# A change to a kernel

A Trainium2 kernel in raw Bass. Each change is traced through the code before it is run; then its result is given, and at the end why.

## The inputs

From the reference program:

~~~python
kernel_name = 'mk_cond_seq_d4_seqx_r4_e9a80c'
~~~

The reference program's inputs, by name, type and shape:

~~~text
x: float32 [4, 512, 288]
cond_1152: float32 [4, 288]
L0_cond_w_adaln: float32 [288, 1728]
L0_cond_b_adaln: float32 [1728]
L0_cond_w_qkv: float32 [288, 864]
L0_cond_b_qkv: float32 [864]
L0_cond_w_proj: float32 [288, 288]
L0_cond_b_proj: float32 [288]
L0_cond_w_gate: float32 [288, 4]
L0_cond_w1: float32 [4, 288, 1152]
L0_cond_b1: float32 [4, 1152]
L0_cond_w2: float32 [4, 1152, 288]
L0_cond_b2: float32 [4, 288]
L1_cond_W_qkv: float32 [288, 864]
L1_cond_b_qkv: float32 [864]
L1_cond_W_proj: float32 [288, 288]
L1_cond_b_proj: float32 [288]
L1_cond_W_fc1: float32 [288, 1152]
L1_cond_b_fc1: float32 [1152]
L1_cond_W_fc2: float32 [1152, 288]
L1_cond_b_fc2: float32 [288]
L1_cond_W_ada: float32 [288, 1728]
L1_cond_b_ada: float32 [1728]
L2_cond_P: float32 [288, 64]
L2_cond_W: float32 [2016, 288]
L2_cond_b: float32 [2016]
L3_cond_ln1_w: float32 [288]
L3_cond_ln1_b: float32 [288]
L3_cond_wq: float32 [288, 288]
L3_cond_wk: float32 [288, 288]
L3_cond_wv: float32 [288, 288]
L3_cond_wo: float32 [288, 288]
L3_cond_wo_b: float32 [288]
L3_cond_ln2_w: float32 [288]
L3_cond_ln2_b: float32 [288]
L3_cond_fc1_w: float32 [288, 1152]
L3_cond_fc1_b: float32 [1152]
L3_cond_fc2_w: float32 [1152, 288]
L3_cond_fc2_b: float32 [288]
L3_cond_ada_w: float32 [288, 1728]
L3_cond_ada_b: float32 [1728]
~~~

## The kernel

This version passes the check below. Parts that the changes do not touch are left out, as marked.

~~~python
from contextlib import ExitStack
import numpy as np
import concourse.bass as bass
from concourse import mybir
ALU = mybir.AluOpType
ACT = mybir.ActivationFunctionType
AX = mybir.AxisListType
F32 = mybir.dt.float32
F32R = mybir.dt.float32r
I32 = mybir.dt.int32
B, N, C = 4, 512, 288
NH = 16
HD = C // NH
HID = 4 * C
NE = 4
RD = 64
P = 128
TT = N // P
KC = 3
CW = C // KC
REP = 4
CR = C - 2 * P
# ... lines 23 to 25 left out
HG = 4
NG = NH // HG
HT = P // HD
QT = -(-2 * NH // HT)
QR = [HD * min(HT, 2 * NH - HT * i) for i in range(QT)]
NU = TT * HG
SCALE = float(HD) ** -0.5
DOUBLINGS = 14
TAYLOR = 6
EPS = [1e-6, 1e-6, 1e-5]
NL = 3
MOD = 6 * C
COL_LN = QT
COL_FC = COL_LN + 4 * KC
NCOL = COL_FC + NE * NJ
LN_STEPS = 20
HH_START, HH_FWD, HH_BWD = 4, 27, 7
# ... lines 43 to 56 stand in the diff
    out = []
    for kind, arg in work.get((kt, place), []):
        if kind == "P" and g and not nxt:
            continue
        if kind == "R" and g + arg >= NG and not nxt:
            continue
        if kind in ("on", "ob") and g == 0 and not prev:
            continue
        if kind[:3] in ("T1", "LN1") and not nxt:
            continue
        if kind[:3] in ("pj", "T2", "LN2", "lg", "lt", "top") and not prev:
            continue
        if kind in ("lg", "lt", "top2") and not moe:
            continue
        out.append((kind, arg))
    return out
def walk(tile, others, pv):
    for g in range(NG):
        for kt in range(TT):
            tile(g, kt, (0, 1))
            others(g, kt, "A")
            tile(g, kt, (2, 3))
            others(g, kt, "B")
            pv(g, kt)
            others(g, kt, "C")
def banks_of_other_work():
    table = {}
    n = 0
    for g in range(NG):
        for kt in range(TT):
            for place in "ABC":
# ... lines 88 to 97 stand in the diff
    eng.wait_ge(sem, value)
    eng.sem_inc(passed, 1)
def kernel_body(nc, a, out):
    modd = nc.dram_tensor("mod_rows", [NL, B, MOD], F32).ap()
    qkd = nc.dram_tensor("qk_rows", [2 * NH, HD, 2, N], F32).ap()
    vd = nc.dram_tensor("skew_rows", [B, RD * RD], F32).ap()
    with ExitStack() as ctx:
        base = [nc.sbuf_base + 31 & ~31]
        def put(name, shape, dt, at):
            size = 4 * int(np.prod(shape[1:]))
            assert at + size <= nc.sbuf_usable_end, (name, at + size)
# ... lines 109 to 116 left out
        wqraw, _ = put("wqraw", [P, KC, 3 * C], F32, base[0])
# ... lines 118 to 124 left out
        onesr = keep("onesr", [2, CR], F32R)
# ... lines 126 to 128 left out
        lgT, _ = put("lgT", [NE, N], F32, base[0])
        tmpx, _ = put("tmpx", [P, C], F32, base[0])
        xn = keep("xn", [P, TT, KC * P])
        hTh = keep("hTh", [P, KC, N], F32R)
        wqt, _ = put("wqt", [P, 3 * C], F32R, base[0])
        hTraw, _ = put("hTraw", [P, KC, N], F32, base[0])
        hTl = keep("hTl", [P, KC, N], F32R)
        stats = keep("stats", [P, TT, 6])
        mv = keep("mv", [P, TT, 2])
# ... lines 138 to 140 left out
        mx = keep("mx", [P, NG, TT, HG])
        nm = keep("nm", [P, NG, TT, 2 * HG], F32R)
        oc = keep("oc", [P, N])
        rsm = keep("rsm", [P, TT, HG])
        rbc = keep("rbc", [P, TT, HG, 32])
        selden = keep("selden", [P, HG])
        nmT = keep("nmT", [2 * HG, N], F32R)
# ... lines 148 to 161 left out
        qs, at = put("qs", [P, NH, N], F32R, region)
        ks, at = put("ks", [P, NH, N], F32R, at)
        oT, at = put("oT", [P, NG, N], F32, at)
        pT, at = put("pT", [P, 2 * HG, N], F32, at)
# ... lines 166 to 180 left out
        assert at <= shared
# ... lines 182 to 184 left out
        xc, at = put("xc", [P, TT, C], F32, at)
        xT, at = put("xT", [CW, KC, N], F32, at)
        assert at <= shared
# ... lines 188 to 196 left out
        assert at <= nc.sbuf_usable_end
        ps = ctx.enter_context(nc.psum_tensor("ps", [P, 8, N], F32))
        def bank(i):
            return ps[:, i, :]
        names = """ld_const ld_x ld_cond ld_wf0 ld_wf1 ld_ada0 ld_ada1 ld_skew ld_gate ld_w ld_p silu_done
            skew_mm skew_out skew_stored0 skew_stored1 sk_tr sk_dve ex_mm ex_ev mod_mm mod_cp mod_rep mod_stored mod_tr md_step
            ln1_step ln2_step xn1_ready xn2_ready xc1_ready xc2_ready tr1_done tr2_done h1_ready h2_ready
            h1r_done h1h_done wq_hi wq_ready qk_mm hi_done lo_done qk_st stack_ld0 stack_ld1 stack_ld2 stack_ld3 ones_ld
            v_mm v_ready max_mm mx_done nh_done nm_ready nm_tr nmT_ready nm_ld0 nm_ld1 st_mm exp_done pv_done
# ... lines 206 to 211 left out
        S = {n: ctx.enter_context(nc.semaphore(n)) for n in names}
        block = ctx.enter_context(nc.Block())
        @block.sync
        def _(sp):
# ... lines 216 to 241 left out
            for l in range(NL):
# ... lines 243 to 255 left out
                sp.dma_start(ks[4 * HD:4 * HD + 2, :, :].rearrange("r h (t n) -> r (h t) n", n=CR).bitcast(F32),
                             onesr[:, :].bitcast(F32).unsqueeze(1).to_broadcast([2, NH * N // CR, CR])).then_inc(S["ones_ld"], 16)
# ... lines 258 to 266 left out
                def stack(i, g):
# ... lines 268 to 270 left out
                    wait_alone(sp, S["pv_done"], i * NU + (TT * g + TT), S["sp_passed"])
                    for to, o, parts in ((qs, 0, (0, 0, 1, 1)), (ks, HG, (0, 1, 0, 1))):
                        for row, part in enumerate(parts):
                            sp.dma_start(to[HD * row:HD * row + HD, HG * g:HG * g + HG, :].bitcast(F32),
                                         qkd[2 * HG * g + o:2 * HG * g + o + HG, :, part, :].rearrange("h d n -> d h n")).then_inc(S[f"stack_ld{g}"], 16)
                def maxima(G, g):
                    sp.wait_ge(S["nmT_ready"], G + 1)
                    for row in range(2):
                        sp.dma_start(qs[4 * HD + row:4 * HD + row + 1, HG * g:HG * g + HG, :].bitcast(F32),
                                     nmT[HG * row:HG * row + HG, :].bitcast(F32)).then_inc(S[f"nm_ld{g % 2}"], 16)
# ... lines 281 to 316 left out
        def _(pool):
# ... lines 318 to 332 left out
                def step(ins):
                    n[0] += 1
                    ins.then_inc(S["hh_step"], 1)
                    wait_alone(pool, S["hh_step"], j * HH_FWD + (HH_START + n[0]), S["pool_passed"])
# ... lines 337 to 365 left out
            with pool.Fori(0, RD) as i:
                j = (RD - 1) - i
                n = [0]
                def step(ins):
                    n[0] += 1
                    ins.then_inc(S["hh_step"], 1)
                    wait_alone(pool, S["hh_step"], i * HH_BWD + (HH_START + RD * HH_FWD + n[0]), S["pool_passed"])
                vj = hV[:, :, bass.ds(j, 1)]
                step(g.tensor_tensor(hp[:, :, :], U[:, :, :], vj.to_broadcast(wide), ALU.mult))
                step(g.tensor_tensor(hp[:, 0, :], hp[:, 0, :], hp[:, 1, :], ALU.add))
                step(g.tensor_tensor(hr[:, 0:RD], hp[:, 0, :], hp[:, 2, :], ALU.add))
                step(g.partition_all_reduce(hR[:, 0:RD], hr[:, 0:RD], CW, RED))
                step(g.tensor_tensor(hr[:, 0:RD], hR[:, 0:RD], hC[:, bass.ds(j, 1)].to_broadcast([CW, RD]), ALU.mult))
                step(g.tensor_tensor(hp[:, :, :], hr[:, 0:RD].unsqueeze(1).to_broadcast(wide), vj.to_broadcast(wide), ALU.mult))
                step(g.tensor_tensor(U[:, :, :], U[:, :, :], hp[:, :, :], ALU.subtract))
                assert n[0] == HH_BWD, n
        @block.tensor
        def _(pe):
            mm, tr = nc.tensor.matmul, nc.tensor.transpose
# ... lines 385 to 389 left out
            for n in range(8):
# ... lines 391 to 394 left out
                for c in range(KC):
                    k = CW + (c == KC - 1)
                    ins = mm(ps[0:B, n % 4, :], silu[0:k, c, :], wf[0:k, (n // 2) % 2, c, (n % 2) * 512:(n % 2) * 512 + 512],
# ... lines 398 to 401 left out
            for l in range(NL):
# ... lines 403 to 405 left out
                for n in range(4):
                    for c in range(KC):
                        k = CW + (c == KC - 1)
                        ins = mm(ps[0:B, 4 + n, 0:MC], silu[0:k, c, :], ada[0:k, l % 2, c, n * MC:(n + 1) * MC],
# ... lines 410 to 426 left out
            def pair_products(to, left, right):
                for h in range(2):
                    for b in range(B):
                        q = (h * B + b) * RD
                        ins = mm(ps[0:RD, to, q:q + RD], left[:, 1 - h, b, :], right[:, h, b, :], start=True, stop=True)
# ... lines 432 to 442 left out
            def attention_work(l, b, prev, nxt):
                G, it = b * NG + B * NG * l, b + B * l
# ... lines 445 to 451 left out
                def qk_tile(i, tile):
                    n = bank_free("P", tile, "lo_done", i * QT + (tile + 1))
                    rows, o = QR[tile], HT * HD * tile
                    for c in range(KC):
                        if tile == 0:
                            pe.wait_ge(S["h1_ready"], i * KC + (c + 1))
                        for k, (w, h) in enumerate(products(c, wqh, wql, hTh, hTl)):
                            ins = mm(ps[0:rows, n, :], w[:, c, o:o + rows], h[:, c, :], start=(c == 0 and k == 0), stop=(c == KC - 1))
                    ins.then_inc(S["qk_mm"], 1)
                def v_tile(t):
                    n = bank_free("V", t, "v_ready", it * TT + (t + 1))
                    for c in range(KC):
                        for k, (w, h) in enumerate(products(c, wqh, wql, hTh, hTl)):
                            ins = mm(ps[:, n, 0:C], h[:, c, t * P:(t + 1) * P], w[:, c, 2 * C:3 * C], start=(c == 0 and k == 0), stop=(c == KC - 1))
                    ins.then_inc(S["v_mm"], 1)
                def turn_maxima(g):
                    n = bank_free("R", g % NG, "nmT_ready", G + (g + 1))
                    pe.wait_ge(S["nm_ready"], G + (g + 1))
                    for qt in range(TT):
                        ins = tr(ps[0:2 * HG, n, qt * P:(qt + 1) * P], nm[:, g % NG, qt, :].bitcast(F32), ident[:, :])
                    ins.then_inc(S["nm_tr"], 1)
                def row_sums(g):
                    n = bank_free("on", g % NG, "rec_done", G + (g + 1))
                    pe.wait_ge(S["oc_done"], G + (g + 2))
                    for qt in range(TT):
                        ins = mm(ps[:, n, qt * HG:(qt + 1) * HG], oc[:, qt * P:(qt + 1) * P], selden[:, :], start=True, stop=True)
                    ins.then_inc(S["on_mm"], 1)
                def turn_reciprocals(g):
                    n = bank_free("ob", g % NG, "oT_ready", G + (g + 2))
                    pe.wait_ge(S["rbc_ready"], G + (g + 1))
                    for qt in range(TT):
                        ins = tr(ps[:, n, qt * P:(qt + 1) * P], rbc[:, qt, :, :].rearrange("p h r -> p (h r)"), ident[:, :])
                    ins.then_inc(S["ob_tr"], 1)
                def turn_layernorm(which, c, i):
                    ready, done, read = (("xn1_ready", "tr1_done", "h1r_done"), ("xn2_ready", "tr2_done", "h2_ready"))[which - 1]
                    n = bank_free(f"T{which}", c, read, i * KC + (c + 1))
                    if c == 0:
                        pe.wait_ge(S[ready], i * TT + TT)
                    if c == KC - 1:
                        pe.wait_ge(S[f"xc{which}_ready"], i + 1)
                    for t in range(TT):
                        ins = tr(ps[:, n, t * P:(t + 1) * P], xn[:, t, c * P:(c + 1) * P], ident[:, :])
                    ins.then_inc(S[done], 1)
                def projection(t, i):
                    n = bank_free("pj", t, "xa_t", i * TT + (t + 1))
                    if t == 0:
                        pe.wait_ge(S["oT_ready"], i * NG + (NG + 1))
                    for g in range(NG):
                        ins = mm(ps[:, n, 0:C], oT[:, g, t * P:(t + 1) * P], wproj[:, g, :], start=(g == 0), stop=(g == NG - 1))
                    ins.then_inc(S["pj_mm"], 1)
                def gate_logits(i, bb):
                    n = bank_free("lg", 0, "lg_cp", i + 1)
                    pe.wait_ge(S["h2_ready"], i * KC + KC)
                    for c in range(KC):
                        ins = mm(ps[0:NE, n, :], wgate[:, c, :], h2T[:, c, bass.ds(bb * N, N)], start=(c == 0), stop=(c == KC - 1))
                    ins.then_inc(S["lg_mm"], 1)
                def turn_logits(i):
                    n = bank_free("lt", 0, "tk_in", i + 1)
                    wait_alone(pe, S["lg_cp"], i + 1, S["pe_passed"])
# ... lines 511 to 525 stand in the diff
                        pe.wait_ge(S[f"nm_ld{g % 2}"], G * 16 + (32 * (g // 2) + 32))
                        pe.wait_ge(S["ones_ld"], 16 * (l + 1))
                    for i in which:
                        h = g * HG + i
                        pe.wait_ge(S["exp_done"], G * NU + (NU * g + kt * HG + i + 1))
                        ins = mm(bank(2 + i % 2), ks[0:4 * HD + 2, h, kt * P:(kt + 1) * P], qs[0:4 * HD + 2, h, :], start=True, stop=True)
                        ins.then_inc(S["st_mm"], 1)
                def value_products(g, kt):
                    pe.wait_ge(S["exp_done"], G * NU + (NU * g + kt * HG + HG + 2))
                    if kt == 0:
                        pe.wait_ge(S["oc_done"], G + (g + 1))
                    if g == 0:
                        pe.wait_ge(S["v_ready"], it * TT + (kt + 1))
                    for i in range(HG):
                        ins = mm(ps[32 * i:32 * i + 32, 4, :], vaug[:, kt, g % NG * HG + i, :], pT[:, kt % 2 * HG + i, :],
                                 start=(kt == 0), stop=(kt == TT - 1), tile_position=(0, 32 * i))
                    ins.then_inc(S["pv_done"], 1)
                def tiles(g, kt, which):
# ... lines 544 to 550 stand in the diff
                            qk_tile(it + (g > 0), arg)
                        elif kind == "R":
                            turn_maxima(g + arg)
                        elif kind == "on":
                            row_sums(g + arg)
                        elif kind == "ob":
                            turn_reciprocals(g + arg)
                        elif kind == "V":
                            v_tile(arg)
                        elif kind == "T1":
                            turn_layernorm(1, arg, it + 1)
                        elif kind == "pj":
                            projection(arg, it - 1)
                        elif kind == "T2":
                            turn_layernorm(2, arg, it - 1)
                        elif kind == "lg":
                            gate_logits(it - 1, b - 1)
                        elif kind == "lt":
# ... lines 569 to 572 left out
                    elif g or prev:
                        value_products(g - 1, TT - 1)
                def all_read():
                    for sem, value in reads.values():
                        pe.wait_ge(S[sem], value)
                def start():
                    for c in range(KC):
                        turn_layernorm(1, c, it)
                    pe.wait_ge(S["wq_ready"], l + 1)
                    for tile in range(QT - 1):
# ... lines 583 to 589 stand in the diff
                    walk(tiles, others, pv)
                    all_read()
                def end():
                    value_products(NG - 1, TT - 1)
                    row_sums(NG - 1)
                    turn_reciprocals(NG - 1)
                    for t in range(TT):
                        projection(t, it)
                    for c in range(KC):
                        turn_layernorm(2, c, it)
# ... lines 600 to 604 left out
            def fc1(p, first, it, j):
                if first and j % NJP == 0:
# ... lines 607 to 609 left out
                for c in range(KC):
                    if j == 0:
                        pe.wait_ge(S["hs_done"], it * KC + (c + 1))
                    for n, (w, h) in enumerate(products(c, w1h, w1l, hh, hl)):
                        ins = mm(bank(j % 3), w[:, c, o:o + P], h[:, c, :], start=(c == 0 and n == 0), stop=(c == KC - 1))
                ins.then_inc(S["fc1_mm"], 1)
            def fc2(p, first, it, j):
                if first and j % NJP == 0:
                    pe.wait_ge(S["w2_ready"], NQ * p + j // NJP + 1)
                pe.wait_ge(S["gl_done"], it * NJ + (j + 4))
                for t in range(TT):
                    if j == 0:
                        pe.wait_ge(S["evac_done"], it * TT + (t + 1))
                    for n, (g, w) in enumerate(((gh, w2h), (gh, w2l), (gl, w2h))):
                        ins = mm(ps[:, 4 + t, 0:C], g[:, j % 3, t * P:(t + 1) * P], w[:, j, :], start=(j == 0 and n == 0),
                                 stop=(j == NJ - 1 and n == 2))
                ins.then_inc(S["fc2_mm"], 1)
            def mlp(p, b, first, prev):
                it = b + B * p
                for j in range(NJ):
                    fc1(p, first, it, j)
                    if j == 1 and prev:
                        fc2(p - first, False, it - 1, NJ - 1)
                    if j >= 2:
                        fc2(p, first, it, j - 2)
                fc2(p, first, it, NJ - 2)
            def rotation():
# ... lines 637 to 641 left out
                for b in range(B):
                    pe.wait_ge(S["evac_done"], 16 * (NE + 1) + TT)
                    ins = mm(ps[0:RD, 4 + b, 0:C], GE[:, b, :], hU[:, :], start=True, stop=True)
                ins.then_inc(S["eu_mm"], 1)
                pe.wait_ge(S["eu_cp"], 1)
                with pe.Fori(0, B) as b:
                    pe.wait_ge(S["xc_done"], b * TT + TT)
                    for c in range(KC):
                        for t in range(TT):
                            ins = tr(ps[0:CW, c, t * P:(t + 1) * P], xc[:, t, c * CW:(c + 1) * CW], ident[:, :])
                        ins.then_inc(S["xt_tr"], 1)
                    for c in range(KC):
                        pe.wait_ge(S["xt_cp"], b * KC + (c + 1))
                        ins = mm(ps[0:RD, 3, :], U[:, c, :], xT[:, c, :], start=(c == 0), stop=(c == KC - 1))
                    ins.then_inc(S["z_mm"], 1)
                    pe.wait_ge(S["z_cp"], b + 1)
                    for t in range(TT):
                        ins = mm(ps[:, 4 + t, 0:C], zT[:, t * P:(t + 1) * P], EUt[:, bass.ds(b, 1), :].rearrange("p a n -> p (a n)"), start=True, stop=True)
# ... lines 660 to 677 left out
        def _(act):
            A = nc.scalar.activation
# ... lines 680 to 684 left out
            A(silu[0:CW, :, :], silu[0:CW, :, :], ACT.Silu).then_inc(S["silu_done"], 1)
            for n in range(8):
# ... lines 687 to 689 left out
                A(vsb[:, n % 2, :], ps[0:B, n % 4, :], ACT.Copy).then_inc(S["skew_out"], 1)
                act.wait_ge(S["skew_out"], n + 1)
                act.dma_start(vd[:, n * 512:(n + 1) * 512], vsb[:, n % 2, :]).then_inc(S[f"skew_stored{n % 2}"], 16)
            for l in range(NL):
# ... lines 694 to 696 left out
                for n in range(4):
                    act.wait_ge(S["mod_mm"], 4 * l + n + 1)
                    A(modsb[:, n * (MOD // 4):(n + 1) * (MOD // 4)], ps[0:B, 4 + n, 0:MOD // 4], ACT.Copy).then_inc(S["mod_cp"], 1)
                act.wait_ge(S["mod_cp"], 4 * l + 4)
                A(modx[:, :, :].rearrange("b s (r c) -> b s r c", c=CR), modsb[:, :].rearrange("b (s c) -> b s c", c=C)[:, :, 2 * P:C].unsqueeze(2)
                  .to_broadcast([B, 6, REP, CR]), ACT.Copy).then_inc(S["mod_rep"], 1)
                act.dma_start(modd[l], modsb[:, :]).then_inc(S["mod_stored"], 16)
            def attention_work(l, b, prev, nxt):
                G, it = b * NG + B * NG * l, b + B * l
                def high_part(i, tile):
                    act.wait_ge(S["qk_mm"], i * QT + (tile + 1))
                    if not (isinstance(i, int) and i == 0 and tile < 2):
                        act.wait_ge(S["qk_st"], i * 16 * QT + 16 * max(0, tile - 1))
                    rows = QR[tile]
                    A(qk[0:rows, tile % 2, 0, :], ps[0:rows, BANK["P", tile], :], ACT.Identity, bias=cols[0:rows, l, tile:tile + 1]).then_inc(S["hi_done"], 1)
                def maxima_out(g):
                    act.wait_ge(S["nm_tr"], G + (g + 1))
                    if not (isinstance(G, int) and G + g == 0):
                        act.wait_ge(S[f"nm_ld{(g - 1) % 2}"], G * 16 + (32 * ((g - 1) // 2) + 32))
                    A(nmT[:, :], ps[0:2 * HG, BANK["R", g % NG], :], ACT.Copy).then_inc(S["nmT_ready"], 1)
                def layernorm_out(which, c, i, bb):
                    act.wait_ge(S[f"tr{which}_done"], i * KC + (c + 1 + 2 * KC * (which == 2)))
                    if which == 1:
                        act.wait_ge(S["v_mm"], i * TT) if not (isinstance(i, int) and i == 0) else None
# ... lines 721 to 723 left out
                    A(dst, ps[:, BANK[f"T{which}", c], :], ACT.Identity, bias=modcol[:, l, 2 * which - 2, c, bass.ds(bb, 1)],
                      scale=modcol[:, l, 2 * which - 1, c, bass.ds(bb, 1)]).then_inc(S[("h1r_done", "h2_ready")[which - 1]], 1)
                def sums_out(g):
                    act.wait_ge(S["pv_done"], G * TT + (TT * (g + 1) + 16))
                    act.wait_ge(S["oT_ready"], G + (g + 1))
                    A(oc[:, :], bank(4), ACT.Copy).then_inc(S["oc_done"], 1)
                def exps(g, kt, which):
                    for i in which:
                        act.wait_ge(S["st_mm"], G * NU + (NU * g + kt * HG + i + 1))
                        act.wait_ge(S["pv_done"], G * TT + (TT * g + kt + 15))
                        A(pT[:, kt % 2 * HG + i, :], bank(2 + i % 2), ACT.Exp, scale=SCALE).then_inc(S["exp_done"], 1)
                def logits_out(i):
                    act.wait_ge(S["lg_mm"], i + 1)
                    A(lgT[:, :], ps[0:NE, BANK["lg", 0], :], ACT.Copy).then_inc(S["lg_cp"], 1)
                def top2_exp(i):
                    act.wait_ge(S["tk_in"], i + 1)
                    A(tk[:, 1, :, :], tk[:, 1, :, :], ACT.Exp).then_inc(S["tk_exp"], 1)
                def others(g, kt, place):
                    for kind, arg in other_work(g, kt, place, prev, nxt, l == 0):
                        if kind == "P":
                            high_part(it + (g > 0), arg)
                        elif kind == "R":
                            maxima_out(g + arg)
                        elif kind == "T1":
                            layernorm_out(1, arg, it + 1, b + 1)
                        elif kind == "T2":
                            layernorm_out(2, arg, it - 1, b - 1)
                        elif kind == "lg":
                            logits_out(it - 1)
                        elif kind == "top2":
# ... lines 754 to 773 left out
            def weights_high(p, k):
# ... lines 775 to 778 left out
                A(w1h[:, :, o], w1raw[:, 0:2, o], ACT.Copy).then_inc(S["hi_w"], 1)
                A(w1t[:, :], w1raw[:, 2, o], ACT.Copy).then_inc(S["hi_w"], 1)
                A(w2h[:, NJP * k:NJP * (k + 1), :], w2raw[:, NJP * k:NJP * (k + 1), :], ACT.Copy).then_inc(S["hi_w"], 1)
            def mlp(l, e, p, b, first, last):
                it = b + B * p
                for j in range(NJ):
                    for k in weights_at(j, first, last):
# ... lines 786 to 790 left out
                    A(gf[:, j % 3, :], bank(j % 3), gelu, bias=bias).then_inc(S["gf_done"], 1)
                    A(gh[:, j % 3, :], bank(j % 3), gelu, bias=bias).then_inc(S["gh_done"], 1)
            for l in range(NL):
                if l == 2:
                    act.wait_ge(S["u_tr"], 1)
                    A(hU[:, :], ps[0:RD, 3, 0:C], ACT.Copy).then_inc(S["u_cp"], 1)
                    act.wait_ge(S["eu_mm"], 1)
                    A(EUt[:, :, :], ps[0:RD, 4:8, 0:C], ACT.Copy).then_inc(S["eu_cp"], 1)
                    with act.Fori(0, B) as b:
                        for c in range(KC):
                            act.wait_ge(S["xt_tr"], b * KC + (KC + c + 1))
                            A(xT[:, c, :], ps[0:CW, c, :], ACT.Copy).then_inc(S["xt_cp"], 1)
                        act.wait_ge(S["z_mm"], b + 1)
                        A(zT[:, :], ps[0:RD, 3, :], ACT.Copy).then_inc(S["z_cp"], 1)
                act.wait_ge(S["md_step"], 18 * (l + 1))
                act.wait_ge(S["ld_w"], 48 * (l + 1))
                A(wqh[:, :, :], wqraw[:, 0:2, :], ACT.Copy).then_inc(S["wq_hi"], 1)
                A(wqt[:, :], wqraw[:, 2, :], ACT.Copy).then_inc(S["wq_hi"], 1)
# ... lines 809 to 825 left out
        def _(dve):
# ... lines 827 to 833 left out
            for l in range(NL):
                dve.wait_ge(S["mod_tr"], l + 1)
                tp = ps[:, 0, 0:4 * KC * B].rearrange("p (s c b) -> p s c b", s=4, c=KC)
                for s in (0, 2):
                    for c in range(KC):
                        lnw = cols[:, l, COL_LN + 3 * s + c:COL_LN + 3 * s + c + 1]
                        lnb = cols[:, l, COL_LN + 3 * s + KC + c:COL_LN + 3 * s + KC + c + 1]
                        V.tensor_scalar(modcol[:, l, s + 1, c, :], tp[:, s + 1, c, :], 1.0, lnw, ALU.add, ALU.mult).then_inc(S["md_step"], 1)
                        V.tensor_scalar(stats[:, 0, 0:B], tp[:, s + 1, c, :], 1.0, lnb, ALU.add, ALU.mult).then_inc(S["md_step"], 1)
                        k = (l * 2 + s // 2) * KC + c
                        dve.wait_ge(S["md_step"], 3 * k + 2)
                        V.tensor_tensor(modcol[:, l, s, c, :], stats[:, 0, 0:B], tp[:, s, c, :], ALU.add).then_inc(S["md_step"], 1)
# ... lines 846 to 849 left out
            V.tensor_tensor(skew[:, :, :], skew[:, :, :], vt, ALU.subtract).then_inc(S["sk_dve"], 1)
            dve.wait_ge(S["sk_dve"], 1)
            for h in range(2):
                V.tensor_scalar(sx[:, h, :, :], skew[:, :, :], (1 - 2 * h) * 2.0 ** -DOUBLINGS, None, ALU.mult).then_inc(S["sk_dve"], 1)
# ... lines 854 to 856 left out
            V.scalar_tensor_tensor(out=flat(ey[:, 0]), in0=flat(sx[:, :, :, :]), scalar=1.0 / TAYLOR, in1=flat(eye8[:, :, :, :]),
                                   op0=ALU.mult, op1=ALU.add).then_inc(S["ex_ev"], 1)
            for i in range(TAYLOR - 1):
                k = TAYLOR - 1 - i
                dve.wait_ge(S["ex_mm"], i + 1)
                if k > 1:
                    V.scalar_tensor_tensor(out=flat(ey[:, (i + 1) % 2]), in0=ps[0:RD, 2 + i % 2, :], scalar=1.0 / k,
                                           in1=flat(eye8[:, :, :, :]), op0=ALU.mult, op1=ALU.add).then_inc(S["ex_ev"], 1)
                else:
                    V.tensor_copy(flat(ey[:, (i + 1) % 2]), ps[0:RD, 2 + i % 2, :]).then_inc(S["ex_ev"], 1)
            with dve.Fori(0, DOUBLINGS // 2) as i:
                for u in range(2):
                    dve.wait_ge(S["ex_mm"], i * 2 + (TAYLOR + u))
                    dve.wait_ge(S["ex_ev"], i * 2 + (TAYLOR + u))
                    q = (TAYLOR - 1 + u) % 2
                    V.scalar_tensor_tensor(out=flat(ey[:, 1 - q]), in0=flat(ey[:, q]), scalar=2.0, in1=ps[0:RD, 2 + q, :],
                                           op0=ALU.mult, op1=ALU.add).then_inc(S["ex_ev"], 1)
            dve.wait_ge(S["ex_ev"], TAYLOR + DOUBLINGS)
# ... lines 875 to 910 stand in the diff
                return gates[:, bass.ds(b, 1), :].rearrange("p a n -> p (a n)")
            def attention_work(l, b, prev, nxt):
                G, it = b * NG + B * NG * l, b + B * l
                def low_part(i, tile):
                    dve.wait_ge(S["hi_done"], i * QT + (tile + 1))
                    rows, slot = QR[tile], tile % 2
                    V.scalar_tensor_tensor(out=qk[0:rows, slot, 1, :], in0=ps[0:rows, BANK["P", tile], :], scalar=cols[0:rows, l, tile:tile + 1],
                                           in1=qk[0:rows, slot, 0, :].bitcast(F32), op0=ALU.add, op1=ALU.subtract).then_inc(S["lo_done"], 1)
                def split_h1(i, c):
                    dve.wait_ge(S["h1r_done"], i * KC + (c + 1))
                    V.tensor_copy(hTh[:, c, :], hTraw[:, c, :]).then_inc(S["h1h_done"], 1)
                    dve.wait_ge(S["h1h_done"], i * KC + (c + 1))
                    if c < 2:
                        V.tensor_tensor(hTl[:, c, :], hTraw[:, c, :], hTh[:, c, :].bitcast(F32), ALU.subtract).then_inc(S["h1_ready"], 1)
# ... lines 925 to 934 stand in the diff
                    dve.wait_ge(S["nh_done"], G + (g + 1))
                    V.scalar_tensor_tensor(out=nm[:, g % NG, :, HG:2 * HG], in0=mx[:, g % NG, :, :], scalar=-1.0,
                                           in1=nm[:, g % NG, :, 0:HG].bitcast(F32), op0=ALU.mult, op1=ALU.subtract).then_inc(S["nm_ready"], 1)
                def v_out(t):
                    dve.wait_ge(S["v_mm"], it * TT + (t + 1))
                    dve.wait_ge(S["pv_done"], it * 16 + 16)
                    V.tensor_tensor(vaug[:, t, :, 0:HD], ps[:, BANK["V", t], 0:C].rearrange("p (h d) -> p h d", h=NH),
                                    rows_b[:, 0, :].rearrange("p (h d) -> p h d", h=NH), ALU.add).then_inc(S["v_ready"], 1)
                def reciprocals(g):
                    dve.wait_ge(S["on_mm"], G + (g + 1))
                    V.reciprocal(rsm[:, :, :].rearrange("p t h -> p (t h)"), ps[:, BANK["on", g % NG], 0:NU]).then_inc(S["rec_done"], 1)
                    dve.wait_ge(S["rec_done"], G + (g + 1))
                    V.tensor_copy(rbc[:, :, :, :], rsm[:, :, :].unsqueeze(3).to_broadcast([P, TT, HG, 32])).then_inc(S["rbc_ready"], 1)
                def normalise(g):
                    dve.wait_ge(S["ob_tr"], G + (g + 1))
                    V.tensor_tensor(oT[:, g % NG, :], ps[:, BANK["ob", g % NG], :], oc[:, :], ALU.mult).then_inc(S["oT_ready"], 1)
                def residual(t, i, bb, last):
                    dve.wait_ge(S["pj_mm"], i * TT + (t + 1))
                    if t == 0:
                        dve.wait_ge(S["tr1_done"], i * KC + {None: 1, True: 2, False: 3}[last] * KC)
                    V.tensor_tensor(tmpx[:, :], ps[:, BANK["pj", t], 0:C], rows_b[:, 1, :], ALU.add).then_inc(S["xa_t"], 1)
                    dve.wait_ge(S["xa_t"], i * TT + (t + 1))
                    V.tensor_tensor(tmpx[:, :], tmpx[:, :], gate_row(bb), ALU.mult).then_inc(S["xa_g"], 1)
                    dve.wait_ge(S["xa_g"], i * TT + (t + 1))
                    V.tensor_tensor(xrow(bb, t), xrow(bb, t), tmpx[:, :], ALU.add).then_inc(S["xa_done"], 1)
# ... lines 960 to 966 stand in the diff
                    for kind, arg in other_work(g, kt, place, prev, nxt, l == 0):
                        if kind == "P":
                            low_part(it + (g > 0), arg)
                        elif kind == "T1":
                            split_h1(it + 1, arg)
                        elif kind == "on":
                            reciprocals(g + arg)
                        elif kind == "ob":
                            normalise(g + arg)
                        elif kind == "V":
                            v_out(arg)
                        elif kind[:3] == "LN1":
                            layernorm(1, it + 1, b + 1, EPS[l], kind[3], (S["tr2_done"], it * KC + KC))
                        elif kind == "pj":
                            residual(arg, it - 1, b - 1, not nxt)
                        elif kind[:3] == "LN2":
                            layernorm(2, it - 1, b - 1, EPS[l], kind[3], (S["tr1_done"], it * KC + (2 * KC if nxt else KC)))
# ... lines 984 to 997 stand in the diff
                def end():
                    reciprocals(NG - 1)
# ... lines 1000 to 1006 stand in the diff
            def top2(b, lt_bank):
                k = [0]
                def step(ins, wait=True):
                    k[0] += 1
                    ins.then_inc(S["tk_step"], 1)
                    if wait:
                        dve.wait_ge(S["tk_step"], b * 9 + k[0])
                dve.wait_ge(S["lg_tr"], b + 1)
                lg, e1, rank, sel = (tk[:, i, :, :] for i in range(4))
                gt, eq = tkc[:, 0, :, :, :], tkc[:, 1, :, :, :]
                step(V.tensor_copy(lg, ps[:, lt_bank, 0:TT * NE].rearrange("p (t e) -> p t e", t=TT)))
                step(V.tensor_reduce(tkm[:, 0, :], lg, AX.X, ALU.max))
                V.tensor_tensor(e1, lg, tkm[:, 0, :].unsqueeze(2).to_broadcast([P, TT, NE]), ALU.subtract).then_inc(S["tk_in"], 1)
                me = lg.unsqueeze(3).to_broadcast([P, TT, NE, NE])
                other = lg.unsqueeze(2).to_broadcast([P, TT, NE, NE])
                step(V.tensor_tensor(gt, other, me, ALU.is_gt), False)
                step(V.tensor_tensor(eq, other, me, ALU.is_equal))
                step(V.tensor_tensor(eq, eq, lowmask[:, :, :, :], ALU.mult))
                step(V.tensor_tensor(gt, gt, eq, ALU.add))
                step(V.tensor_reduce(rank, gt, AX.X, ALU.add))
                dve.wait_ge(S["tk_exp"], b + 1)
                step(V.scalar_tensor_tensor(out=sel.rearrange("p t e -> p (t e)"), in0=rank.rearrange("p t e -> p (t e)"), scalar=1.5,
                                            in1=e1.rearrange("p t e -> p (t e)"), op0=ALU.is_lt, op1=ALU.mult))
                step(V.tensor_reduce(tkm[:, 1, :], sel, AX.X, ALU.add))
                V.reciprocal(tkm[:, 0, :], tkm[:, 1, :]).then_inc(S["tk_r"], 1)
                dve.wait_ge(S["tk_r"], b + 1)
                V.tensor_tensor(cw[:, bass.ds(b * TT, TT), :], sel, tkm[:, 0, :].unsqueeze(2).to_broadcast([P, TT, NE]),
                                ALU.mult).then_inc(S["cw_ready"], 1)
                assert k[0] == 9, k
            def split_input(i, b):
                if not (isinstance(i, int) and i == 0):
# ... lines 1038 to 1040 left out
                for c in range(KC):
                    dve.wait_ge(S["hh_done"], i * KC + (c + 1))
                    src = h2T[:, c, bass.ds(b * N, N)]
                    if c < 2:
                        V.tensor_tensor(hl[:, c, :], src, hh[:, c, :].bitcast(F32), ALU.subtract).then_inc(S["hs_done"], 1)
                    else:
                        V.scalar_tensor_tensor(out=hl[:, c, :], in0=hh[:, c, :].bitcast(F32), scalar=masks[:, 0:1], in1=src,
                                               op0=ALU.mult, op1=ALU.add).then_inc(S["hs_done"], 1)
            def weights_low(p, k):
# ... lines 1050 to 1052 left out
                V.tensor_tensor(w1l[:, 0:2, o], w1raw[:, 0:2, o], w1h[:, :, o].bitcast(F32), ALU.subtract)
                V.scalar_tensor_tensor(out=w1l[:, 2, o], in0=w1t[:, :].bitcast(F32), scalar=masks[:, 1:2], in1=w1raw[:, 2, o],
                                       op0=ALU.mult, op1=ALU.add).then_inc(S["w1_ready"], 1)
                dve.wait_ge(S["hi_w"], n + 3)
                V.tensor_tensor(w2l[:, q, :], w2raw[:, q, :], w2h[:, q, :].bitcast(F32), ALU.subtract).then_inc(S["w2_ready"], 1)
            def bias_out(p, i):
                dve.wait_ge(S["fc2_mm"], i * NJ + (NJ + 3))
                if not (isinstance(i, int) and i == 0):
                    dve.wait_ge(S["xm_done"], i * TT)
                for t in range(TT):
                    V.tensor_tensor(tmp[:, t, :], ps[:, 4 + t, 0:C], b2b[:, p % 2, :], ALU.add).then_inc(S["evac_done"], 1)
            def add_mlp(l, e, i, b, t):
                dve.wait_ge(S["evac_done"], i * TT + (TT + t + 1))
                src = tmp[:, t, :]
                if l == 0:
                    V.scalar_tensor_tensor(out=src, in0=src, scalar=cw[:, bass.ds(b * TT + t, 1), e:e + 1].rearrange("p a n -> p (a n)"),
                                           in1=gate_row(b), op0=ALU.mult, op1=ALU.mult).then_inc(S["gm_done"], 1)
                else:
                    V.tensor_tensor(src, src, gate_row(b), ALU.mult).then_inc(S["gm_done"], 1)
                dve.wait_ge(S["gm_done"], i * TT + (t + 1))
                V.tensor_tensor(xrow(b, t), xrow(b, t), src, ALU.add).then_inc(S["xm_done"], 1)
            def mlp(l, e, p, b, prev, next_batch, first, last):
                it = b + B * p
                for j in range(NJ):
                    for k in weights_at(j, first, last):
# ... lines 1078 to 1081 left out
                    V.tensor_tensor(gl[:, j % 3, :], gf[:, j % 3, :], gh[:, j % 3, :].bitcast(F32), ALU.subtract).then_inc(S["gl_done"], 1)
# ... lines 1083 to 1089 left out
            for l in range(NL):
                if l == 1:
                    dve.wait_ge(S["xm_done"], TT * B * NE)
                if l == 2:
                    with dve.Fori(0, B) as b:
                        for t in range(TT):
# ... lines 1096 to 1098 left out
                            V.tensor_copy(xc[:, t, :], xrow(b, t)).then_inc(S["xc_done"], 1)
                        for t in range(TT):
                            dve.wait_ge(S["r_mm"], b * TT + (t + 1))
                            V.tensor_tensor(xrow(b, t), xrow(b, t), ps[:, 4 + t, 0:C], ALU.add).then_inc(S["xr_done"], 1)
# ... lines 1103 to 1106 left out
                V.tensor_tensor(wql[:, 0:2, :], wqraw[:, 0:2, :], wqh[:, :, :].bitcast(F32), ALU.subtract)
                V.scalar_tensor_tensor(out=wql[:, 2, :], in0=wqt[:, :].bitcast(F32), scalar=masks[:, 1:2], in1=wqraw[:, 2, :],
                                       op0=ALU.mult, op1=ALU.add).then_inc(S["wq_ready"], 1)
# ... lines 1110 to 1131 left out
def kernel(**inputs):
# ... lines 1133 to 1136 left out
    def split_heads(w):
        o = np.zeros((NH, 32, C), f)
        o[:, :HD] = w.reshape(NH, HD, C)
# ... lines 1140 to 1196 left out
~~~

## The check

Each version is built for the chip and then run in the instruction-level simulator with its race detector on. The run must end, and the outputs must be finite and agree with the reference within bounds. A version can fail by a data race, a semaphore race, a deadlock, NaN or inf, wrong values, a read of memory that it has not written, or a refusal by the build. The simulator fills memory that was never written with NaN and refuses most reads of bytes that still belong to an earlier tile.

## Change 1, to the kernel above

~~~diff
--- before.py
+++ after.py
@@ -43,14 +43,15 @@
 RSQRT_MAGIC = 0x5F3759DF
 def other_work(g, kt, place, prev, nxt, moe):
     work = {(kt_, p): list(w) for kt_, p, w in (
-        (0, "A", [("P", (4, 0, 2, 3)[g])]), (0, "B", [("P", 1)] if g == 1 else []), (1, "A", [("R", 1)]), (1, "C", [("on", -1)]), (2, "B", [("ob", -1)]))}
+        (0, "A", [("P", (4, None, 2, 3)[g])] if g != 1 else []), (1, "A", [("R", 1)]), (1, "C", [("on", -1)]), (2, "B", [("ob", -1)]))}
     own = {
-        0: [(0, "C", [("V", 0), ("V", 1), ("LN1a", 0)]), (1, "B", [("V", 2), ("LN1b", 0)]), (1, "C", [("V", 3)]), (2, "A", [("LN1c", 0)]),
-            (2, "C", [("T1", 0)]), (3, "A", [("T1", 1)]), (3, "B", [("T1", 2)])],
-        1: [(0, "C", [("pj", 0), ("pj", 1)]), (1, "B", [("pj", 2)]), (1, "C", [("pj", 3)]), (2, "C", [("LN2a", 0)]), (3, "A", [("LN2b", 0)]),
-            (3, "B", [("LN2c", 0)])],
-        2: [(0, "C", [("T2", 0)]), (1, "B", [("T2", 1)]), (1, "C", [("T2", 2)]), (3, "A", [("lg", 0)])],
-        3: [(2, "C", [("lt", 0)]), (3, "A", [("top2", 0)])],
+        0: [(0, "B", [("LN1a", 0)]), (0, "C", [("V", 0)]), (1, "A", [("LN1b", 0)]), (1, "B", [("V", 1)]), (1, "C", [("LN1c", 0)]),
+            (2, "A", [("V", 2), ("LN1d", 0)]), (2, "C", [("V", 3)]), (3, "A", [("LN1e", 0)]), (3, "B", [("LN1f", 0)]), (3, "C", [("T1", 0)])],
+        1: [(0, "A", [("T1", 1)]), (0, "B", [("T1", 2)]), (0, "C", [("P", 0)]), (1, "A", [("P", 1)]), (1, "B", [("pj", 0)]), (1, "C", [("pj", 1)]),
+            (2, "A", [("pj", 2), ("pj", 3)]), (3, "A", [("LN2a", 0)]), (3, "B", [("LN2b", 0)]), (3, "C", [("LN2c", 0)])],
+        2: [(0, "B", [("LN2d", 0)]), (0, "C", [("LN2e", 0)]), (1, "B", [("LN2f", 0)]), (2, "A", [("T2", 0)]), (2, "C", [("T2", 1)]),
+            (3, "A", [("T2", 2)]), (3, "C", [("lg", 0)])],
+        3: [(2, "A", [("lt", 0)]), (3, "A", [("top2", 0)])],
     }[g]
     for kt_, p, w in own:
         work.setdefault((kt_, p), []).extend(w)
@@ -88,10 +89,11 @@
                 for kind, arg in other_work(g, kt, place, True, True, True):
                     if kind[:2] in ("LN", "to"):
                         continue
-                    table[kind, (g + arg) % NG if kind in ("R", "on", "ob") else arg] = 5 + n % 3
+                    table[kind, (g + arg) % NG if kind in ("R", "on", "ob") else arg] = 6 + n % 2
                     n += 1
     return table
 BANK = banks_of_other_work()
+MAX_BANKS = (0, 1, 5)
 def weights_at(j, first, last):
     return [k for k, at, when in ((0, 6, last), (1, 0, first), (2, 4, first)) if when and j == at]
 def wait_alone(eng, sem, value, passed):
@@ -511,15 +513,16 @@
                     for t in range(TT):
                         ins = tr(ps[:, n, t * NE:(t + 1) * NE], lgT[:, t * P:(t + 1) * P], ident[0:NE, 0:NE])
                     ins.then_inc(S["lg_tr"], 1)
-                def max_tiles(g, qt, which):
+                def max_tiles(g, qt, which, first):
                     if qt == 0 and which[0] == 0:
                         pe.wait_ge(S[f"stack_ld{g % NG}"], G * 32 + (128 * (g // NG) + 128))
                     for i in which:
-                        u = 16 * g + qt * HG + i
-                        if u >= 2 or not isinstance(G, int) or G > 0:
-                            pe.wait_ge(S["mx_done"], G * NU + (u - 1))
+                        u = NU * g + qt * HG + i
+                        v = u - first
+                        if u >= 3 or not isinstance(G, int) or G > 0:
+                            pe.wait_ge(S["mx_done"], G * NU + (u - min(v, 2)))
                         h = (g % NG) * HG + i
-                        ins = mm(bank(i % 2), qs[0:4 * HD, h, qt * P:(qt + 1) * P], ks[0:4 * HD, h, :], start=True, stop=True)
+                        ins = mm(bank(MAX_BANKS[v % 3]), qs[0:4 * HD, h, qt * P:(qt + 1) * P], ks[0:4 * HD, h, :], start=True, stop=True)
                         ins.then_inc(S["max_mm"], 1)
                 def score_tiles(g, kt, which):
                     if kt == 0 and which[0] == 0:
@@ -544,7 +547,7 @@
                     for i in which:
                         score_tiles(g, kt, (i,))
                         if g + 2 < NG or nxt:
-                            max_tiles(g + 2, kt, (i,))
+                            max_tiles(g + 2, kt, (i,), 2 * NU)
                 def others(g, kt, place):
                     for kind, arg in other_work(g, kt, place, prev, nxt, l == 0):
                         if kind == "P":
@@ -583,7 +586,7 @@
                         qk_tile(it, tile)
                     for g in range(2):
                         for qt in range(TT):
-                            max_tiles(g, qt, range(HG))
+                            max_tiles(g, qt, range(HG), 0)
                     turn_maxima(0)
                     all_read()
                 def steps():
@@ -875,36 +878,40 @@
             V.tensor_copy(GE[:, :, :], ey[:, (TAYLOR - 1) % 2, 1, :, :]).then_inc(S["setup_done"], 1)
             def layernorm(which, i, b, eps, parts, xn_free=None):
                 ln = S[f"ln{which}_step"]
-                k = [{"a": 0, "b": TT, "c": LN_STEPS}[parts[0]]]
+                k = [{"a": 0, "b": 2, "c": TT, "d": TT + 10, "e": LN_STEPS, "f": LN_STEPS}[parts[0]]]
                 def step(ins, wait=True):
                     k[0] += 1
                     ins.then_inc(ln, 1)
                     if wait:
                         wait_alone(dve, ln, i * LN_STEPS + k[0], S["dve_passed"])
                 var, y, u, w = (nwt[:, n, :] for n in range(4))
-                if "a" in parts:
-                    for t in range(TT):
-                        step(V.bn_stats(stats[:, t, :], xrow(b, t)), t == TT - 1)
-                if "b" in parts:
-                    for t in range(TT):
-                        step(V.bn_aggr(mv[:, t, :], stats[:, t, :]), t == TT - 1)
-                    step(V.tensor_scalar(var, mv[:, :, 1], eps, None, ALU.add))
-                    step(V.tensor_scalar(u.bitcast(I32), var.bitcast(I32), 1, None, ALU.logical_shift_right))
-                    step(V.tensor_scalar(y.bitcast(I32), u.bitcast(I32), -1.0, float(RSQRT_MAGIC), ALU.mult, ALU.add))
-                    for _ in range(3):
-                        step(V.tensor_tensor(u, y, y, ALU.mult))
-                        step(V.scalar_tensor_tensor(out=w, in0=u, scalar=-0.5, in1=var, op0=ALU.mult, op1=ALU.mult))
-                        step(V.scalar_tensor_tensor(out=y, in0=w, scalar=1.5, in1=y, op0=ALU.add, op1=ALU.mult))
-                if "c" in parts:
-                    assert k[0] == LN_STEPS, k
-                    if xn_free:
-                        dve.wait_ge(*xn_free)
-                    for t in range(TT):
-                        V.tensor_scalar(xn[:, t, 0:C], xrow(b, t), mv[:, t, 0:1], y[:, t:t + 1],
-                                        ALU.subtract, ALU.mult).then_inc(S[f"xn{which}_ready"], 1)
-                    dve.wait_ge(S[f"xn{which}_ready"], i * TT + TT)
-                    V.tensor_copy(xn[:, :, C:KC * P].rearrange("p t (r c) -> p t r c", c=CR),
-                                  xn[:, :, 2 * P:C].unsqueeze(2).to_broadcast([P, TT, REP - 1, CR])).then_inc(S[f"xc{which}_ready"], 1)
+                for part in parts:
+                    if part in "ab":
+                        for t in (0, 1) if part == "a" else (2, 3):
+                            step(V.bn_stats(stats[:, t, :], xrow(b, t)), t == TT - 1)
+                    if part == "c":
+                        for t in range(TT):
+                            step(V.bn_aggr(mv[:, t, :], stats[:, t, :]), t == TT - 1)
+                        step(V.tensor_scalar(var, mv[:, :, 1], eps, None, ALU.add))
+                        step(V.tensor_scalar(u.bitcast(I32), var.bitcast(I32), 1, None, ALU.logical_shift_right))
+                        step(V.tensor_scalar(y.bitcast(I32), u.bitcast(I32), -1.0, float(RSQRT_MAGIC), ALU.mult, ALU.add))
+                    if part in "cd":
+                        for _ in range(1 if part == "c" else 2):
+                            step(V.tensor_tensor(u, y, y, ALU.mult))
+                            step(V.scalar_tensor_tensor(out=w, in0=u, scalar=-0.5, in1=var, op0=ALU.mult, op1=ALU.mult))
+                            step(V.scalar_tensor_tensor(out=y, in0=w, scalar=1.5, in1=y, op0=ALU.add, op1=ALU.mult))
+                    if part == "e":
+                        assert k[0] == LN_STEPS, k
+                        if xn_free:
+                            dve.wait_ge(*xn_free)
+                    if part in "ef":
+                        for t in (0, 1) if part == "e" else (2, 3):
+                            V.tensor_scalar(xn[:, t, 0:C], xrow(b, t), mv[:, t, 0:1], y[:, t:t + 1],
+                                            ALU.subtract, ALU.mult).then_inc(S[f"xn{which}_ready"], 1)
+                    if part == "f":
+                        dve.wait_ge(S[f"xn{which}_ready"], i * TT + TT)
+                        V.tensor_copy(xn[:, :, C:KC * P].rearrange("p t (r c) -> p t r c", c=CR),
+                                      xn[:, :, 2 * P:C].unsqueeze(2).to_broadcast([P, TT, REP - 1, CR])).then_inc(S[f"xc{which}_ready"], 1)
             def xrow(b, t):
                 return xres[:, bass.ds(b * TT + t, 1), :].rearrange("p a n -> p (a n)")
             def gate_row(b):
@@ -925,10 +932,10 @@
                     else:
                         V.scalar_tensor_tensor(out=hTl[:, c, :], in0=hTh[:, c, :].bitcast(F32), scalar=masks[:, 0:1], in1=hTraw[:, c, :],
                                                op0=ALU.mult, op1=ALU.add).then_inc(S["h1_ready"], 1)
-                def maxima(g, qt, which):
+                def maxima(g, qt, which, first):
                     for i in which:
                         dve.wait_ge(S["max_mm"], G * NU + (NU * g + qt * HG + i + 1))
-                        V.tensor_reduce(mx[:, g % NG, qt, i:i + 1], bank(i % 2), AX.X, ALU.max).then_inc(S["mx_done"], 1)
+                        V.tensor_reduce(mx[:, g % NG, qt, i:i + 1], bank(MAX_BANKS[(NU * g + qt * HG + i - first) % 3]), AX.X, ALU.max).then_inc(S["mx_done"], 1)
                 def negate(g):
                     dve.wait_ge(S["mx_done"], G * NU + NU * (g + 1))
                     V.tensor_scalar(nm[:, g % NG, :, 0:HG], mx[:, g % NG, :, :], -1.0, None, ALU.mult).then_inc(S["nh_done"], 1)
@@ -960,7 +967,7 @@
                     dve.wait_ge(S["xa_done"], i * TT + (t + 1))
                 def tiles(g, kt, which):
                     if g + 2 < NG or nxt:
-                        maxima(g + 2, kt, which)
+                        maxima(g + 2, kt, which, 2 * NU)
                         if kt == TT - 1 and which[-1] == HG - 1:
                             negate(g + 2)
                 def others(g, kt, place):
@@ -984,14 +991,14 @@
                         elif kind == "top2":
                             top2(b - 1, BANK["lt", 0])
                 def start():
-                    layernorm(1, it, b, EPS[l], "abc")
+                    layernorm(1, it, b, EPS[l], "abcdef")
                     for c in range(KC):
                         split_h1(it, c)
                     for tile in range(QT - 1):
                         low_part(it, tile)
                     for g in range(2):
                         for qt in range(TT):
-                            maxima(g, qt, range(HG))
+                            maxima(g, qt, range(HG), 0)
                         negate(g)
                 def steps():
                     walk(tiles, others, lambda g, kt: None)
@@ -1000,7 +1007,7 @@
                     normalise(NG - 1)
                     for t in range(TT):
                         residual(t, it, b, None)
-                    layernorm(2, it, b, EPS[l], "abc", (S["tr1_done"], it * KC + KC))
+                    layernorm(2, it, b, EPS[l], "abcdef", (S["tr1_done"], it * KC + KC))
                     if l == 0:
                         top2(b, BANK["lt", 0])
                 return start, steps, end
~~~

### Trace

1. Hunks in order.
- `other_work`: new places for V, LN, T1, P0/P1, pj, T2, lg and lt. LN1 and LN2 go from three parts to six.
- `BANK`: `5 + n % 3` becomes `6 + n % 2`. `MAX_BANKS = (0, 1, 5)`.
- PE `max_tiles`: three rotating banks, a new `first`, and a new `mx_done` wait. Callers pass `2 * NU` or 0.
- DVE `layernorm`: parts a to f over `stats`, `mv`, `nwt`, `xn`, with `ln*_step`, `xn*_ready`, `xc*_ready`.
- DVE `maxima`: the same three banks. `start` and `end` pass "abcdef".

2. Does the max rotation overwrite a bank that is still being read? PE has `v = u - first`, writes `MAX_BANKS[v % 3]` and waits for `G * NU + (u - min(v, 2))`.
- At start with G=0, u=0,1,2 use banks 0,1,5 with no wait. u=3 waits for 1, so item 0 has been read before bank 0 is rewritten. u=31 waits for 29, so item 28 (bank 1, 31%3=1) has been read.
- In steps, u=32 has v=0 and waits for 32, so everything from start is read. u=33 waits for 32, and u=34 waits for 32. u=35 (bank 0) waits for 33, which is item 32.
- A later batch has G=4b and restarts the rotation at v=0: all 64 maxima of the earlier step are counted before v=0 passes.
DVE indexes with `(NU * g + qt * HG + i - first) % 3`, the same number, and waits for `max_mm` u+1. Each reuse follows the read from that bank.

3. Who else uses bank 5? `BANK` now yields only 6 and 7, scores use 2 and 3, and PV uses 4.
- Outside attention, the mod products use `ps[0:B, 4 + n, ...]` and ACT copies them out. The first max tile lies behind `h1_ready`, which needs `h1r_done`, which needs modcol, fed from those copies.
- fc2 and the rotation use `4 + t`. DVE reads those banks in `bias_out` or `xr_done` work before the next layer's layernorm increments `xn1_ready`, and PE waits for that in `turn_layernorm` before any max tile.
- In the other direction, fc2 waits for `gl_done`, which lies behind LN2 and thus behind every maximum.
Bank 5 has an ordered handover on both sides.

4. Can two banks for the other work deadlock? `bank_free` waits for the last reader registered for that bank. Its body is left out; its calls and `all_read` show the scheme. All engines follow one list, so a reader sits at the same place as its PE item. The exception is lt at g=3 (2,A), read by `top2` at (3,A). Between them PE has only ob at (2,B), numbered one after lt and so on the other bank. ob itself waits for the on reader at (1,C). When moe is off, ob shares the bank of on, and `rbc_ready` already follows `rec_done`. In start, P0 and P1 share a bank (P0, R, P1 numbered consecutively); P1 waits for `lo_done` of P0, which DVE's loop gives in tile order. No cycle appears.

5. V against PV. `value_products(g, kt-1)` runs at `pv(g, kt)`, after place B, as far as the printed `elif g or prev` branch shows; the other branch is left out. Value products 0 at kt=1 need V0 at (0,C). Products 1 at kt=2 need V1 at (1,B), products 2 at kt=3 need V2 at (2,A), and products 3 at g=1, kt=0 need V3 at (2,C). All are issued earlier. `v_out` also waits for `pv_done` of the earlier batch, whose last product is issued at g=0, kt=0, before (0,C).

6. Layernorm counts. Part a: k goes 0 to 2. b starts at 2 and ends at 4 with the wait on t=3. c starts at 4: four aggregates, three scalar steps and one round of three give 14 = TT+10. d adds 6, giving 20. e asserts 20, and f starts at 20. In "abcdef" the count also reaches 20 at e. Are `stats` read before they land? b's last step waits for count 4, which includes part a's two. The two halves of `xn_ready` add to 4 before the replicated columns are copied. Sequence order is kept: LN1f at g=0 (3,B), LN2a at g=1 (3,A), LN2f at g=2 (1,B), so `nwt` and `mv` are never shared by two live norms.

7. `tmpx` and `lgT` are put at the base where `xn` is then kept, so they share its bytes. Does residual overwrite live xn? T1 runs at g=0 (3,C), g=1 (0,A) and (0,B). The first pj at (1,B) waits for `tr1_done` (it-1)*3+9 = it*3+6, all of T1 for it+1. LN2e at g=2 (0,C) waits for the same value and follows the residuals, which end with a wait for `xa_done`. lg at g=2 (3,C) waits for all `h2_ready`, so T2 has read xn before `lgT` is written. lt reads it at g=3, and `top2` waits for `lg_tr` before the next LN1e. LN1e waits for `tr2_done` it*3+3, the earlier T2 set. Each overlay is separated by a wait.

8. `hTraw` is put where `hTl` is kept. ACT's T1 copy waits for `v_mm` i*TT with i=it+1, meaning all four V of this batch; P4 at g=0 (0,A) precedes them on PE, whose matmuls complete in order by the Trainium skill's TensorE page. P0 at g=1 (0,C) waits for `h1_ready` c+1 for each c, supplied at the three preceding T1 places. qk slots: P0 and P1 wait for 5*i stores, P2 for one more. Those thresholds depend on tile order, which is unchanged.

9. SP's dispatch of tile stores and stacks is left out. If it walks the same list, the order is P0, R, P1. Tiles 0 and 1 (rows 0 to 13) cover stack 0 (rows 0 to 7), first needed by `max_tiles(4)` at g=2; P1 is at g=1 (1,A), well ahead. Stack 1 needs tile 2 at g=2 (0,A), used at g=3. Stacks 2 and 3 take tiles 3 and 4, at g=3 and the next g=0. A store of both tiles ahead of `maxima(2)` would also be harmless, since scores of g=2 come after P1.

10. Filters: P at g=1 is dropped when `nxt` is false, by `g and not nxt`. T1 and LN1 drop likewise, and the LN2, pj and T2 family drops without `prev`. Slices `kind[:3]` and `kind[3]` handle the letters d, e and f. The operands keep their engines and shapes; no space is added.

11. Weighing: no fault is found in the printed lines. The riskiest new access is the max product into bank 5 and its reuse, closed by `u - min(v, 2)` on `mx_done`. Next is the moved residual on `tmpx` over xn, closed by the `tr1_done` wait. The residue of doubt is SP's unseen order. The forecast is a pass.

Verdict before the run: it passes the check (chance of passing: 85 in 100).

### Result

The version passed the check.

## Why change 1 passed

A near version failed with a data race:

~~~text
PsumBankConflict: PSUM bank conflict (core 0): PE WRITE(ps) and the earlier DVE READ(ps) both use PSUM bank 0, partitions 0-31, and nothing orders them: the earlier instruction is DVE instruction #150 and engine PE is only synchronized with DVE instructions through #148.
Prior Instruction I-14828 : DVE TensorReduce wait:S[max_mm]>=31 out=[dt.float32@mx_77_set+30:[[64, 128], [1, 1]]] in=[dt.float32@ps_set:[[4096, 128], [1, 512]]] op=AluOpType.max axis=AxisListType.X  update:S[mx_done]++1
[cut]
~~~

From that version to this one:

~~~diff
--- before.py
+++ after.py
@@ -520,5 +520,5 @@
                         u = NU * g + qt * HG + i
                         v = u - first
-                        if v >= 3 or not isinstance(G, int) or G > 0:
+                        if u >= 3 or not isinstance(G, int) or G > 0:
                             pe.wait_ge(S["mx_done"], G * NU + (u - min(v, 2)))
                         h = (g % NG) * HG + i
~~~

The riskiest place is the handover from `start` to `steps`. `max_tiles` restarts its rotation there: `v = u - first` with `first` changing from 0 to `2 * NU` = 32.

In `start` the last items, 30 and 31, use `MAX_BANKS[0]` and `MAX_BANKS[1]`, banks 0 and 1. Item 32 has v = 0 and writes bank 0 again, only two items after 30. The distance-three rule `u - 2` does not cover that. `u - min(v, 2)` does: items 32, 33 and 34 all wait for `mx_done` 32, so every maximum of `start` has been read. Item 35 waits for 33, which is item 32, the earlier user of bank 0.

The guard must also let that wait run in the first batch, where G is the integer 0. `u >= 3` does.

The near version tested `v >= 3`, so in the first batch items 32 to 34 issued without any `mx_done` wait. Its message names a DVE TensorReduce waiting for `max_mm`>=31 with output `mx`+30, which is item 30 reading bank 0. PE was synchronised through DVE #148, two before #150: item 31's wait for 29 covers item 28. The PE write is not named by id; item 32 is the likely one.

The PSUM page says engines sharing a bank and quadrant at once collide. The order itself comes from the code.

On a chip. No chip run of this version is shown, and a pass in the simulator leaves that open.

The trace in hindsight. The forecast was right. Step 2 decided it: its numbers for items 3, 31, 32, 33, 34 and 35 recount correctly, and it ran across the change of `first`, where the near version fails.

One slip in step 2: "A later batch has G=4b" holds only for l = 0; the code gives `b * NG + B * NG * l`, so 4b + 16l. The conclusion stands, since 64 maxima per batch match the 4 that G gains.

Step 4 rested on the left-out body of `bank_free`, and step 9 on the left-out SP dispatch. The pass settles both doubts for the simulator: no deadlock, and the stacks arrived in a usable order.

To carry over. When a rotation over PSUM banks restarts at a phase boundary, check the first trips after the restart by hand, including whether the guard that skips the wait counts from the restart or from the very first item.
